# A change to a kernel

A Trainium2 kernel in raw Bass. Each change is traced through the code before it is run; then its result is given, and at the end why.

## The inputs

From the reference program:

~~~python
kernel_name = 'mk_perceiver_d2_seqx_r4_f7acd6'
~~~

The reference program's inputs, by name, type and shape:

~~~text
x: float32 [2, 256, 256]
ctx_1024: float32 [2, 4096, 256]
L0_xattn_Wq: float32 [256, 256]
L0_xattn_bq: float32 [256]
L0_xattn_Wk: float32 [256, 256]
L0_xattn_bk: float32 [256]
L0_attn_Wq: float32 [256, 256]
L0_attn_bq: float32 [256]
L0_attn_Wk: float32 [256, 256]
L0_attn_bk: float32 [256]
L0_attn_Wv: float32 [256, 256]
L0_attn_bv: float32 [256]
L0_attn_Wo: float32 [256, 256]
L0_attn_bo: float32 [256]
L0_attn_beta: float32 [1]
L0_ffn_cn_w1: float32 [256, 256]
L0_ffn_cn_b1: float32 [256]
L0_ffn_cn_w2: float32 [256, 128]
L0_ffn_cn_b2: float32 [128]
L0_ffn_cn_w3: float32 [128, 64]
L0_ffn_cn_b3: float32 [64]
L0_ffn_cn_w4: float32 [64, 1]
L0_ffn_cn_b4: float32 [1]
L0_ffn_gc_w1: float32 [256, 128]
L0_ffn_gc_b1: float32 [128]
L0_ffn_gc_w2: float32 [128, 64]
L0_ffn_gc_b2: float32 [64]
L0_ffn_gc_w3: float32 [64, 1]
L0_ffn_gc_b3: float32 [1]
L0_ffn_adaptive_range: float32 [1]
L1_xattn_Wq: float32 [256, 256]
L1_xattn_bq: float32 [256]
L1_xattn_Wk: float32 [256, 256]
L1_xattn_bk: float32 [256]
L1_xattn_Wv: float32 [256, 256]
L1_xattn_bv: float32 [256]
L1_attn_Q: float32 [16, 64, 256]
L1_attn_K: float32 [16, 64, 256]
L1_attn_VO: float32 [16, 256, 256]
L1_ffn_in_proj_w: float32 [768, 256]
L1_ffn_in_proj_b: float32 [768]
L1_ffn_out_proj_w: float32 [256, 256]
L1_ffn_out_proj_b: float32 [256]
L1_ffn_ln1_g: float32 [256]
L1_ffn_ln1_b: float32 [256]
L1_ffn_ln2_g: float32 [256]
L1_ffn_ln2_b: float32 [256]
L1_ffn_wg: float32 [256, 8]
L1_ffn_w1: float32 [8, 256, 1024]
L1_ffn_b1: float32 [8, 1024]
L1_ffn_w2: float32 [8, 1024, 256]
L1_ffn_b2: float32 [8, 256]
~~~

## The kernel

This version passes the check below. Parts that the changes do not touch are left out, as marked.

~~~python
from contextlib import ExitStack
from itertools import chain
import math
import numpy as np
import concourse.bass as bass
from concourse import mybir
ALU = mybir.AluOpType
ACT = mybir.ActivationFunctionType
AX = mybir.AxisListType
F32 = mybir.dt.float32
F16 = mybir.dt.float16
U32 = mybir.dt.uint32
P = 128
B, SEQ, D = 2, 256, 256
N = B * SEQ
NT = N // P
DC = D // P
# ... lines 18 to 32 left out
H2, D2 = 64, 4
# ... lines 34 to 40 left out
COL = {n: i for i, n in enumerate(COLS)}
# ... lines 42 to 59 left out
PE, ACTE, DVE = range(3)
# ... lines 61 to 101 left out
def side_steps(engine, L, half, steps):
    for which in range(2):
        for _ in range(SIDE_AT[L][which][engine].count(half)):
# ... lines 105 to 116 left out
def build(nc, x, ctx, consts, cols, w_x, w_a, w_ao, b_a, w_f1, w_f2, w_f3, w_f4, w_g1, w_g2, w_g3, w_y, w_yv, b_yv,
          w_l, w_vo, w_in, w_out, rows6, w_gate, w_e1, b_e1, w_e2, b_e2, consts6, out):
    with ExitStack() as stack:
# ... lines 120 to 122 left out
        def s(name):
            if name not in sems:
                sems[name] = stack.enter_context(nc.semaphore(name))
            return sems[name]
        ps = stack.enter_context(nc.psum_tensor("ps", [P, 8, 512], F32))
# ... lines 128 to 134 left out
        X = sb("X", [P, NT, D])
# ... lines 136 to 139 left out
        ident, tri, tris = const[:, 0, :], const[:, 1, :], const[:, 2, :]
# ... lines 141 to 154 left out
        S = arena[:, 0:SRING * CH].rearrange("p (n k) -> p n k", n=SRING)
# ... lines 156 to 159 left out
        xnT = work[:, 2560:3072].rearrange("p (c n) -> p c n", c=DC)
# ... lines 161 to 166 left out
        F2 = work[:, 0:2048].rearrange("p (t f) -> p t f", t=2)
        qk2 = [work[:, 3072:3584], work[:, 2048:2560]]
        v2 = work[:, 3584:4096].rearrange("p (t d) -> p t d", t=2)
        t2 = work[:, 2560:3072]
        s2 = sb("s2", [P, P])
# ... lines 172 to 175 left out
        xnT_of = lambda what, b: in_chunks(fX[b]) if what in "fy" else xnT
        qT_of = lambda what, b: in_chunks(fA[b]) if what == "y" else qT
        h1, h2, h3 = [in_chunks(a) for a in fA], fB, [a[0:64, 0:SEQ] for a in fA]
        th, cpl, tw = fB, fB, h1
# ... lines 180 to 187 left out
        wf1 = cut(2816, (DC, D))
# ... lines 189 to 233 left out
        id16 = s2[:, 0:64].bitcast(F16)
# ... lines 235 to 249 left out
        def queries_times_keys(engine, j):
            q = qkv[:, j:NT:2, 0:256].unsqueeze(2).broadcast_to([P, 2, 2, D])
            k = qkv[:, j:NT:2, 256:512].unsqueeze(1).broadcast_to([P, 2, 2, D])
            return engine.tensor_tensor(prods[j].rearrange("p (l m d) -> p l m d", l=2, m=2), q, k, ALU.mult)
        block = stack.enter_context(nc.Block())
        @block.sync
        def _(sp):
            sp.dma_start(X[:, 0:2, :], x_tiles[:, 0:2]).then_inc(s("x_in0"), 16)
# ... lines 258 to 266 left out
            for g in range(NG):
# ... lines 268 to 273 left out
                if g == 1:
                    sp.dma_start(X[:, 2:4, :], x_tiles[:, 2:4]).then_inc(s("x_in1"), 16)
# ... lines 276 to 279 left out
                if g == 6:
                    for dst, src in ((wf1, w_f1), (wf2, w_f2), (wf3, w_f3), (wg1, w_g1),
# ... lines 282 to 336 left out
            for b in range(B):
                sp.wait_ge(s("x_final"), b + 1)
                sp.dma_start(out_tiles[:, 2 * b:2 * b + 2], X[:, 2 * b:2 * b + 2, :]).then_inc(s("stored"), 16)
            sp.wait_ge(s("stored"), 16 * B)
        @block.tensor
        def _(pe):
            def keep_busy(n, to):
                o = ones[:, :].bitcast(F16)
                for _ in range(n):
                    pe.matmul(ps[:, to, 0:SEQ], o[:, 0:P], o, start=True, stop=True, skip_group_check=True)
# ... lines 347 to 353 left out
                        mm = pe.transpose(ps[:, side_banks(what, b)[0], (c * 2 + t) * P:(c * 2 + t + 1) * P],
                                          xn_of(what, b)[:, t, c * P:(c + 1) * P], ident)
                mm.then_inc(s("xn_turned"), 1)
            def project(what, b):
                k = (what == "y") * B + b
                b0, b1, b2 = side_banks(what)
                xnT, qT = xnT_of(what, b), qT_of(what, b)
                yield
                yield
                turn_norm(what, b)
                yield
                pe.wait_ge(s("xnT"), NORM[what, b] + 1)
                pe.wait_ge(s("wx_in"), 16 if what == "x" else 32)
                for e in range(DC):
                    for c in range(DC):
                        mm = pe.matmul(ps[:, b1, e * SEQ:(e + 1) * SEQ], wx[:, 0, c, e * P:(e + 1) * P], xnT[:, c, :],
                                       start=(c == 0), stop=(c == DC - 1))
                mm.then_inc(s("px_q"), 1)
                yield
                pe.wait_ge(s("qT"), k + 1)
                bk = COL[what + "_bk0"]
                for t in range(2):
                    for e in range(DC):
                        pe.matmul(ps[:, b0, t:t + 1], qT[:, e, t * P:(t + 1) * P], col[:, bk + e:bk + e + 1],
                                  start=(e == 0), stop=(e == DC - 1))
                for c in range(DC):
                    for e in range(DC):
                        mm = pe.matmul(ps[:, b2, c * SEQ:(c + 1) * SEQ], wx[:, 1, e, c * P:(c + 1) * P], qT[:, e, :],
                                       start=(e == 0), stop=(e == DC - 1))
                mm.then_inc(s("px_qt"), 1)
                yield
            def linear_attention(b):
                b0, b1, b2 = side_banks("a", b)
                yield
                yield
                turn_norm("a", b)
                yield
                pe.wait_ge(s("xnT"), NORM["a", b] + 1)
                pe.wait_ge(s("wa_in"), 48)
                lhs = lambda t, c: xnT[:, c, t * P:(t + 1) * P]
                for t in range(2):
                    for c in range(DC):
                        pe.matmul(ps[:, b1, t * D:(t + 1) * D], lhs(t, c), wa[:, c, 512:768], start=(c == 0), stop=(c == DC - 1))
                for t in range(2):
                    for c in range(DC):
                        mm = pe.matmul(ps[:, b0 if t == 0 else b2, :], lhs(t, c), wa[:, c, 0:512],
                                       start=(c == 0), stop=(c == DC - 1))
                    mm.then_inc(s("a_qkv"), 1)
                    yield
                for _ in range(LA_WAIT):
# ... lines 404 to 421 stand in the diff
                mm.then_inc(s("a_oT_ps"), 1)
                yield
                pe.wait_ge(s("a_oT"), b + 1)
                for t in range(2):
                    for c in range(DC):
                        mm = pe.matmul(ps[:, b1, t * D:(t + 1) * D], t2[:, (c * 2 + t) * P:(c * 2 + t + 1) * P], wao[:, c, :],
                                       start=(c == 0), stop=(c == DC - 1))
                mm.then_inc(s("a_out"), 1)
                yield
            def feed_forward(b):
                xnT = xnT_of("f", b)
                yield
                yield
                turn_norm("f", b)
                yield
                pe.wait_ge(s("xnT"), NORM["f", b] + 1)
                pe.wait_ge(s("wf_in"), 112)
                for i in range(CYCLES):
                    n = b * CYCLES + i
                    if i:
                        pe.wait_ge(s("f_x"), n)
                    for m in range(2):
# ... lines 444 to 458 stand in the diff
                        pe.wait_ge(s("f_gs"), 3 * b + 1)
                        pe.matmul(ps[0:64, 7, 1:2], wg2, g1s, start=True, stop=True).then_inc(s("f_g"), 1)
                    yield
                    pe.wait_ge(s("f_h2"), n + 1)
                    pe.matmul(ps[0:64, 3, SEQ:2 * SEQ], wf3, h2[b], start=True, stop=True).then_inc(s("f_3"), 1)
                    if i == 0:
                        pe.wait_ge(s("f_gs"), 3 * b + 2)
                        pe.wait_ge(s("wrep"), 2)
                        pe.matmul(ps[:, 7, 2:3], wg3, g2s[0:64, :], start=True, stop=True).then_inc(s("f_g"), 1)
                    yield
                    pe.wait_ge(s("f_h3"), n + 1)
                    if i == 0:
                        pe.wait_ge(s("f_gs"), 3 * b + 3)
                    pe.matmul(ps[:, 7, SEQ:2 * SEQ], wf4, h3[b], start=True, stop=True).then_inc(s("f_4"), 1)
                    yield
                    yield
                pe.wait_ge(s("f_x"), (b + 1) * CYCLES)
                for t in range(2):
                    for c in range(DC):
                        mm = pe.transpose(ps[:, 2, (t * 2 + c) * P:(t * 2 + c + 1) * P], xnT[:, c, t * P:(t + 1) * P], ident)
                mm.then_inc(s("f_back"), 1)
                yield
            def prep(g):
                pe.wait_ge(s("ctx_hi"), g + 1)
                pe.wait_ge(s("ctx_lo"), g + 1)
                if g >= 1:
                    pe.wait_ge(s("ctT_hi"), g)
                    pe.wait_ge(s("ctT_lo"), g)
                for h in range(2):
                    to = ps[:, 2 + h, :].bitcast(F16).rearrange("p (t c k) -> p t c k", t=KT, c=DC)
                    for t in range(KT):
                        for c in range(DC):
                            mm = pe.transpose(to[:, t, c, :], CN[:, g * KT + t, h, c * P:(c + 1) * P],
                                              ident16[:, :])
                mm.then_inc(s("ctT_ps"), 1)
            def scores(L, u, c, midway):
                n, b = L * NJ + u * NCH + c, u // 2
                if c == 0 and u % 2 == 0:
                    pe.wait_ge(s("qt_lo"), B * L + b + 1)
                    pe.wait_ge(s("qt_hi"), B * L + b + 1)
                if L == 0:
                    g = b * NCH + c
                    if g < PE_TURNS:
                        pe.wait_ge(s("ctT_hi"), g + 1)
                        pe.wait_ge(s("ctT_lo"), g + 1)
                    elif u % 2 == 0:
                        pe.wait_ge(s("ctT_in%d" % (g % 2)), 16 * ((g - PE_TURNS) // 2 + 1))
                if n >= 2:
                    pe.wait_ge(s("score_copied"), n - 1)
                if c == 1 and u % 2 == 0 and L * NU + u:
# ... lines 509 to 583 left out
            def low_rank_attention():
                for b in range(B):
                    pe.wait_ge(s("xnT"), NORM["l", b] + 1)
                    for j in range(H5 // 2):
# ... lines 588 to 591 left out
                        for i in range(2):
                            for c in range(DC):
                                for k, (wh, xh) in enumerate(((0, 0), (0, 1), (1, 0))):
                                    mm = pe.matmul(ps[:, n % 4, i * SEQ:(i + 1) * SEQ], wl[:, j, wh, (2 * c + i) * P:(2 * c + i + 1) * P],
                                                   xT5[:, xh, c, b * SEQ:(b + 1) * SEQ], start=(c == 0 and k == 0),
# ... lines 597 to 600 left out
                def scores5(i):
# ... lines 602 to 604 left out
                    for p in range(2):
                        j, t = in_step(i, p)
                        for n, (qh, kh) in enumerate(((0, 0), (0, 1), (1, 0))):
                            for e in range(2):
                                r = slice(64 * e, 64 * e + 64)
                                mm = pe.matmul(ps[:, e, p * SEQ:(p + 1) * SEQ],
                                               QK5[r, qh, j, 0, b * SEQ + t * P:b * SEQ + (t + 1) * P],
                                               QK5[r, kh, j, 1, b * SEQ:(b + 1) * SEQ], start=(n == 0), stop=(n == 2))
# ... lines 613 to 623 left out
                def mix5(i):
# ... lines 625 to 628 left out
                    for d in range(DC):
                        n = 0
                        for u in range(2):
                            pu = slice(u * SEQ, (u + 1) * SEQ)
                            for xh, pt in ((0, pth), (1, pth), (0, ptl)):
                                mm = pe.matmul(ps[:, 4 + i % 2, d * SEQ:(d + 1) * SEQ], xl5[b][:, xh, u, d * P:(d + 1) * P],
# ... lines 635 to 740 left out
            def experts():
# ... lines 742 to 762 left out
                for g in range(E6 // 2):
                    to = ps[:, 2 + g, 0:SEQ].bitcast(F16)
# ... lines 765 to 791 left out
                def down(g):
# ... lines 793 to 797 left out
                    for half in range(2):
                        pe.wait_ge(s("m_hT"), 2 * g + 1 + half)
                        for f in range(half * FC // 2, (half + 1) * FC // 2):
# ... lines 801 to 828 left out
            for _ in range(4):
                next(first)
            prep(0)
            for _ in first:
                pass
            side0, attention1 = chain(linear_attention(0), feed_forward(0), project("y", 0)), linear_attention(1)
            attend(0, (project("x", 1), side0))
            between(PE, side0, attention1)
            side1, entry = chain(feed_forward(1), project("y", 1)), enter_low_rank()
            attend(1, (side1, entry))
            for _ in entry:
                pass
            low_rank_attention()
            last_attention()
            experts()
        @block.scalar
        def _(act):
            def project(what, b):
                k = (what == "y") * B + b
                yield
                yield
                yield
                yield
                act.wait_ge(s("px_qt"), k + 1)
                if k >= 2:
                    act.wait_ge(s("score"), (b + 1) * 2 * NCH)
                act.activation(qtl[:, 0, :, b * SEQ:(b + 1) * SEQ], bank(7, a=DC), ACT.Copy).then_inc(s("qt_hi"), 1)
                yield
            def linear_attention(b):
                yield
                yield
                yield
                yield
                for t in range(2):
                    yield
                    act.wait_ge(s("a_sub"), 2 * b + t + 1)
                    act.activation(qk2[t], qk2[t], ACT.Exp, scale=becol).then_inc(s("a_exp"), 1)
                for _ in range(LA_WAIT - 1):
                    yield
                for t in range(2):
                    yield
                    yield
                    yield
                act.wait_ge(s("a_oT_ps"), b + 1)
                act.activation(t2, ps[:, side_banks("a", b)[0], :], ACT.Copy).then_inc(s("a_oT"), 1)
                yield
                yield
            def feed_forward(b):
                yield
                yield
# ... lines 879 to 892 stand in the diff
                    yield
                    act.wait_ge(s("f_2"), n + 1)
                    act.activation(h2[b], ps[:, 3, 0:SEQ], ACT.Gelu, bias=C("cn_b2")).then_inc(s("f_h2"), 1)
                    if i == 0:
                        act.wait_ge(s("f_g"), 3 * b + 2)
                        act.activation(g2s[0:64, :], ps[0:64, 7, 1:2], ACT.Gelu, bias=C("gc_b2", 64)).then_inc(s("f_gs"), 1)
                    yield
                    act.wait_ge(s("f_3"), n + 1)
                    act.activation(h3[b], ps[0:64, 3, SEQ:2 * SEQ], ACT.Gelu, bias=C("cn_b3", 64)).then_inc(s("f_h3"), 1)
                    if i == 0:
                        act.wait_ge(s("f_g"), 3 * b + 3)
                        if b:
                            act.wait_ge(s("f_cA"), b)
                        act.activation(tg, ps[:, 7, 2:3], ACT.Tanh, bias=b3h, scale=0.5).then_inc(s("f_gs"), 1)
                    yield
                    act.wait_ge(s("f_4"), n + 1)
                    if n >= 1:
                        act.wait_ge(s("f_x"), n)
                    act.activation(th[b], ps[:, 7, SEQ:2 * SEQ], ACT.Tanh, bias=b4h, scale=0.5).then_inc(s("f_th"), 1)
                    yield
                    yield
                yield
            def cut_hi(g):
                act.wait_ge(s("ctx_in%d" % (g % 2)), 16 * (g // 2 + 1))
                act.activation(CN[:, g * KT:(g + 1) * KT, 0, :], stage[:, g % 2], ACT.Copy).then_inc(s("ctx_hi"), 1)
            def prep_out(g):
                act.wait_ge(s("ctT_ps"), g + 1)
                act.activation(CT[:, g * KT:(g + 1) * KT, 0], ps[:, 2, :].bitcast(F16).rearrange("p (t c k) -> p t c k", t=KT, c=DC),
                               ACT.Copy).then_inc(s("ctT_hi"), 1)
            def exp(L, u, c):
                j = L * NJ + u * NCH + c
                if c == 0:
                    act.wait_ge(s("ebias"), L * NU + u + 1)
                    act.wait_ge(s("score_copied"), L * NJ + (u + 1) * NCH)
                act.activation(S[:, j % SRING, :], S[:, j % SRING, :], ACT.Exp, bias=ebias[:, u:u + 1],
                               scale=SCALES[L], accum_out=ls[:, u, c:c + 1]).then_inc(s("exp"), 1)
            def pt_hi(L, u, c):
                j = L * NJ + u * NCH + c
                act.wait_ge(s("pt"), j + 1)
                if j >= PRING:
                    act.wait_ge(s("av"), j - PRING + 1)
                act.activation(PH[j % PRING], ps[:, 4 + j % 2, :], ACT.Copy).then_inc(s("pt_hi"), 1)
            def score_copy(L, u, c):
                n = L * NJ + u * NCH + c
                act.wait_ge(s("score"), n + 1)
                if n >= SRING:
                    act.wait_ge(s("pt"), n - SRING + 1)
                act.activation(S[:, n % SRING, :], ps[:, n % 2, :], ACT.Copy).then_inc(s("score_copied"), 1)
            def attend(L, side_of):
                order = ORDER
# ... lines 943 to 960 left out
            def xT_hi(b):
                act.wait_ge(s("xn_turned"), NORM["l", b] + 1)
                act.activation(xT5[:, 0, :, b * SEQ:(b + 1) * SEQ], bank(side_banks("l", b)[0], a=DC), ACT.Copy).then_inc(s("l_xT_hi"), 1)
# ... lines 964 to 973 left out
            def low_rank_attention():
# ... lines 975 to 980 left out
                for b in range(B):
                    cols = slice(b * SEQ, (b + 1) * SEQ)
# ... lines 983 to 991 left out
                def exp5(i):
# ... lines 993 to 995 left out
                    for t in range(2):
                        act.activation(P5[:, i % 2, t, :], ps[:, i % 2, t * SEQ:(t + 1) * SEQ], ACT.Exp, bias=nb5[:, i % 2, t:t + 1],
# ... lines 998 to 1028 left out
            def last_part():
# ... lines 1030 to 1040 left out
                    else:
                        for k in range(2):
                            act.activation(y1[:, 0, k:NT:2, :], x0[:, k:NT:2, :], ACT.Copy).then_inc(s("m_y1_hi"), 1)
                act.wait_ge(s("m_sub8"), 1)
                act.activation(e8, e8, ACT.Exp).then_inc(s("m_exp8"), 1)
                act.wait_ge(s("m_dis_ps"), 1)
                act.activation(disT[:, 0, :], ps[:, 0, :], ACT.Copy).then_inc(s("m_dis"), 1)
                for g in (0, 2):
                    act.wait_ge(s("m_ST_ps"), g + 1)
                    act.activation(ST[:, g, :], ps[:, 2 + g, 0:SEQ].bitcast(F16), ACT.Copy).then_inc(s("m_ST"), 1)
                for g in range(E6 // 2):
                    act.wait_ge(s("m_h_ps"), g + 1)
                    if g >= 2:
                        act.wait_ge(s("m_hT_ps"), g - 1)
                    act.activation(hh[g % 2][:, 0:512], ps[:, 0, :], ACT.Copy).then_inc(s("m_h"), 1)
                    if g:
                        y_hi(g - 1)
                y_hi(E6 // 2 - 1)
            C = lambda name, n=P: col[0:n, COL[name]:COL[name] + 1]
            act.wait_ge(s("const_in"), 32)
            act.activation(becol, C("beta"), ACT.Exp).then_inc(s("becol"), 1)
            act.wait_ge(s("becol"), 1)
            act.wait_ge(s("halves"), 1)
            cut_hi(0)
            cut_hi(1)
            prep_out(0)
            for _ in project("x", 0):
                pass
            side0, attention1 = chain(linear_attention(0), feed_forward(0), project("y", 0)), linear_attention(1)
            attend(0, (project("x", 1), side0))
            between(ACTE, side0, attention1)
            side1, entry = chain(feed_forward(1), project("y", 1)), enter_low_rank()
            attend(1, (side1, entry))
            for _ in entry:
                pass
            low_rank_attention()
            last_part()
        @block.gpsimd
        def _(pool):
            def layernorm(what, b):
                pool.wait_ge(s("var"), NORM[what, b] + 1)
                nh = col[:, COL["neghalf"]:COL["neghalf"] + 1].broadcast_to([P, 2])
                pool.tensor_tensor(rstd[:, :], mv[:, :, 1], nh, ALU.pow).then_inc(s("rstd"), 1)
            def linear_attention(b):
                layernorm("a", b)
                pool.wait_ge(s("xn"), NORM["a", b] + 1)
                pool.wait_ge(s("wa_in"), 48)
                xs = X[:, 2 * b:2 * b + 2, :]
                pool.tensor_tensor(xs, xs, ba[:, 768:1024].unsqueeze(1).broadcast_to([P, 2, D]), ALU.add).then_inc(s("x_bo"), 1)
                for t in range(2):
                    n = 2 * b + t
# ... lines 1092 to 1100 stand in the diff
                layernorm("x", b)
            for g in range(POOL_CUTS, NG):
                pool.wait_ge(s("ctx_in%d" % (g % 2)), 16 * (g // 2 + 1))
                pool.wait_ge(s("ctx_hi"), g + 1)
                if g == POOL_CUTS:
                    pool.wait_ge(s("ctx_lo"), g)
                pool.tensor_tensor(CN[:, g * KT:(g + 1) * KT, 1, :], stage[:, g % 2], CN[:, g * KT:(g + 1) * KT, 0, :],
                                   ALU.subtract).then_inc(s("ctx_lo"), 1)
            linear_attention(0)
            layernorm("f", 0)
            linear_attention(1)
            if Y0_AT > 1:
                layernorm("y", 0)
            layernorm("f", 1)
            layernorm("y", 1)
            layernorm("l", 0)
            for j in range(H5 // 2):
                pool.wait_ge(s("wl_hi"), j + 1)
                pool.tensor_tensor(wl[:, j, 1], wl_stage[:, j], wl[:, j, 0], ALU.subtract).then_inc(s("wl_lo"), 1)
            layernorm("l", 1)
            for h in range(H5):
                pool.wait_ge(s("vo_hi"), h + 1)
                pool.tensor_tensor(vo[:, h, 1], vo_stage[:, h % 4], vo[:, h, 0], ALU.subtract).then_inc(s("vo_lo"), 1)
            nh = col[:, COL["neghalf"]:COL["neghalf"] + 1].broadcast_to([P, 2])
            def biases(k, tiles):
                w = [P, tiles.stop - tiles.start, D]
                pool.wait_ge(s("w6_in"), 16 * 14)
                pool.wait_ge(s("xn_turned"), NORM["m", k] + 1)
                pool.tensor_tensor(x0[:, tiles, :], x0[:, tiles, :], b6o.unsqueeze(1).broadcast_to(w), ALU.add).then_inc(s("x_bo"), 1)
                pool.tensor_tensor(X[:, tiles, :], X[:, tiles, :], ln2b.unsqueeze(1).broadcast_to(w), ALU.add).then_inc(s("x_beta"), 1)
            layernorm("m", 0)
            biases(0, slice(0, 2))
            layernorm("m", 1)
            biases(1, slice(2, 3))
            pool.wait_ge(s("m_qkv0"), 6)
            queries_times_keys(pool, 0).then_inc(s("m_prod"), 1)
            layernorm("m", 2)
            for k, pair in enumerate((slice(0, NT, 2), slice(1, NT, 2), slice(0, 2), slice(2, 4))):
                pool.wait_ge(s("m_var"), k + 1)
                pool.tensor_tensor(rstd4[:, pair], mv4[:, pair, 1], nh, ALU.pow).then_inc(s("m_rstd"), 1)
                if k == 0:
                    biases(2, slice(3, 4))
        @block.vector
        def _(dve):
            steps = [0]
            def link(ins):
                steps[0] += 1
                ins.then_inc(s("dve_chain"), 1)
                dve.wait_ge(s("dve_chain"), steps[0])
            told = {}
            def publish(ins, name):
                told[name] = told.get(name, 0) + 1
                ins.then_inc(s(name), 1)
                dve.wait_ge(s(name), told[name])
            C = lambda name, n=P: col[0:n, COL[name]:COL[name] + 1]
            def layernorm(what, b, to=None, tiles=None):
# ... lines 1157 to 1161 left out
                for t, x in enumerate(tiles):
                    last = dve.bn_stats(bst[:, t, :], X[:, x, :])
# ... lines 1164 to 1172 left out
                for t, x in enumerate(tiles):
                    last = dve.tensor_scalar(to[:, t, :], X[:, x, :], mv[:, t, 0:1], rstd[:, t:t + 1],
                                             ALU.subtract, ALU.mult)
                last.then_inc(s("xn"), 1)
            def turned(what, b):
                k = NORM[what, b]
                dve.wait_ge(s("xn_turned"), k + 1)
                dve.tensor_copy(xnT_of(what, b), bank(side_banks(what, b)[0], a=DC)).then_inc(s("xnT"), 1)
            def project(what, b):
                k = (what == "y") * B + b
                b0, b1, b2 = side_banks(what)
                qT = qT_of(what, b)
                yield from layernorm(what, b)
                yield
                turned(what, b)
                yield
                dve.wait_ge(s("px_q"), k + 1)
                if k >= 1:
                    dve.wait_ge(s("px_qt"), k)
                for e in range(DC):
                    last = dve.tensor_scalar(qT[:, e, :], ps[:, b1, e * SEQ:(e + 1) * SEQ], C("%s_bq%d" % (what, e)), None, ALU.add)
                last.then_inc(s("qT"), 1)
                yield
                dve.wait_ge(s("px_qt"), k + 1)
                r = slice(2 * b, 2 * b + 2)
                if k >= 2:
                    dve.wait_ge(s("exp"), (b + 1) * 2 * NCH)
                link(dve.tensor_copy(rq[:, r], ps[:, b0, 0:2]))
                dve.tensor_scalar(rqs[:, r], rq[:, r], SCALES[k // 2], SHIFT, ALU.mult, ALU.add)
                dve.wait_ge(s("qt_hi"), k + 1)
                dve.tensor_tensor(qtl[:, 1, :, b * SEQ:(b + 1) * SEQ], bank(b2, a=DC), qtl[:, 0, :, b * SEQ:(b + 1) * SEQ],
                                  ALU.subtract).then_inc(s("qt_lo"), 1)
                yield
            def linear_attention(b):
                b0, b1, b2 = side_banks("a", b)
                dve.wait_ge(s("wa_in"), 48)
                yield from layernorm("a", b)
                yield
                turned("a", b)
                yield
                heads4 = lambda t: qk2[t].rearrange("p (g d) -> p g d", d=D2)
                for t in range(2):
                    n = 2 * b + t
                    dve.wait_ge(s("a_qkv"), n + 1)
                    dve.tensor_tensor(v2[:, t, :], ps[:, b1, t * D:(t + 1) * D], ba[:, 512:768], ALU.add)
                    link(dve.tensor_tensor(qk2[t], ps[:, b0 if t == 0 else b2, :], ba[:, 0:512], ALU.add))
                    yield
                    if n:
                        dve.wait_ge(s("a_sub"), n)
                    link(dve.tensor_reduce(s2[:, :], heads4(t), AX.X, ALU.max))
                    publish(dve.tensor_tensor(heads4(t), heads4(t), s2[:, :].unsqueeze(2).broadcast_to([P, P, D2]), ALU.subtract), "a_sub")
                yield
                for t in range(2):
                    dve.wait_ge(s("a_exp"), 2 * b + t + 1)
                    keys, ksum = heads4(t)[:, H2:2 * H2, :], s2[:, 0:H2]
                    link(dve.tensor_reduce(ksum, keys, AX.X, ALU.add))
                    link(dve.reciprocal(ksum, ksum))
                    publish(dve.tensor_tensor(keys, keys, ksum.unsqueeze(2).broadcast_to([P, H2, D2]), ALU.mult), "a_soft")
                    yield
                for _ in range(LA_WAIT - 3):
# ... lines 1233 to 1254 stand in the diff
                xs = X[:, 2 * b:2 * b + 2, :]
                dve.wait_ge(s("x_bo"), b + 1)
                link(dve.tensor_tensor(xs, xs, bank(b1, a=2), ALU.add))
                yield
            def feed_forward(b):
                xnT = xnT_of("f", b)
                dve.wait_ge(s("wf_in"), 112)
                if b == 0:
                    dve.tensor_copy(wf4, w41[:, 0:1].broadcast_to([64, P])).then_inc(s("wrep"), 1)
                    dve.tensor_copy(wg3, w41[:, 1:2].broadcast_to([64, P])).then_inc(s("wrep"), 1)
                yield from layernorm("f", b)
                yield
                turned("f", b)
                dve.wait_ge(s("xnT"), NORM["f", b] + 1)
                dve.tensor_reduce(gsum, xnT, AX.X, ALU.add).then_inc(s("f_sum"), 1)
                yield
                for i in range(CYCLES):
                    n = b * CYCLES + i
                    for _ in range(4):
                        yield
                    if i == 0:
                        dve.wait_ge(s("f_gs"), 3 * b + 3)
                        dve.tensor_scalar(cA, tg, cA7, 0.1, ALU.mult, ALU.add).then_inc(s("f_cA"), 1)
                        dve.wait_ge(s("f_cA"), b + 1)
                    dve.wait_ge(s("f_th"), n + 1)
                    link(dve.tensor_scalar(cpl[b], th[b], cB, cA, ALU.mult, ALU.add))
                    dve.scalar_tensor_tensor(tw[b][:, 0, :], xnT[:, 1, :], C("sgn0"), cpl[b], ALU.mult, ALU.mult)
                    link(dve.scalar_tensor_tensor(tw[b][:, 1, :], xnT[:, 0, :], C("sgn1"), cpl[b], ALU.mult, ALU.mult))
                    publish(dve.tensor_tensor(xnT, xnT, tw[b], ALU.add), "f_x")
                    yield
                dve.wait_ge(s("f_back"), b + 1)
                xs = X[:, 2 * b:2 * b + 2, :]
                link(dve.tensor_tensor(xs, xs, bank(2, a=2), ALU.add))
                yield
            def cut_lo(g):
                if g >= POOL_CUTS:
                    return
                dve.wait_ge(s("ctx_in%d" % (g % 2)), 16 * (g // 2 + 1))
                dve.wait_ge(s("ctx_hi"), g + 1)
                dve.tensor_tensor(CN[:, g * KT:(g + 1) * KT, 1, :], stage[:, g % 2], CN[:, g * KT:(g + 1) * KT, 0, :],
                                  ALU.subtract).then_inc(s("ctx_lo"), 1)
            def prep_out(g):
                dve.wait_ge(s("ctT_ps"), g + 1)
                dve.tensor_copy(CT[:, g * KT:(g + 1) * KT, 1].rearrange("p t c k -> p t (c k)").bitcast(U32),
                                ps[:, 3, :].bitcast(U32).rearrange("p (t k) -> p t k", t=KT)).then_inc(s("ctT_lo"), 1)
            def score_max(L, u, c):
                n = L * NJ + u * NCH + c
                dve.wait_ge(s("score_copied"), n + 1)
                dve.tensor_reduce(mx[:, u, c:c + 1], S[:, n % SRING, :], AX.X, ALU.max).then_inc(s("score_max"), 1)
                if c < NCH - 1:
                    return
                dve.wait_ge(s("score_max"), n + 1)
                link(dve.tensor_reduce(mrow[:, u:u + 1], mx[:, u, :], AX.X, ALU.max))
                link(dve.tensor_scalar(negb[:, u:u + 1], mrow[:, u:u + 1], rq[:, u:u + 1], -SCALES[L], ALU.add, ALU.mult))
# ... lines 1309 to 1315 left out
            def finish(L, u):
                dve.wait_ge(s("exp"), L * NJ + (u + 1) * NCH)
                link(dve.tensor_reduce(lsum[:, u:u + 1], ls[:, u, :], AX.X, ALU.add))
                link(dve.reciprocal(rl[:, u:u + 1], lsum[:, u:u + 1]))
                dve.wait_ge(s("av"), L * NJ + (u + 1) * NCH)
                if L == 0:
                    xs = X[:, u, :]
                    link(dve.scalar_tensor_tensor(xs, ps[:, acc_bank(u), 0:D], rl[:, u:u + 1], xs, ALU.mult, ALU.add))
                    publish(dve.scalar_tensor_tensor(xs, ps[:, acc_bank(u), D:2 * D], rl[:, u:u + 1], xs, ALU.mult, ALU.add), "acc_free")
                else:
                    if u:
                        dve.wait_ge(s("y_onT_ps"), u)
                    link(dve.tensor_scalar(on, ps[:, acc_bank(u), 0:D], rl[:, u:u + 1], None, ALU.mult))
                    dve.scalar_tensor_tensor(on, ps[:, acc_bank(u), D:2 * D], rl[:, u:u + 1], on, ALU.mult, ALU.add).then_inc(s("y_on"), 1)
# ... lines 1330 to 1332 left out
            def finish_v(u):
                dve.wait_ge(s("y_v"), u + 1)
                dve.wait_ge(s("wyv_in"), 32)
                xs = X[:, u, :]
                link(dve.tensor_tensor(xs, xs, ps[:, 6, D:2 * D], ALU.add))
                publish(dve.tensor_tensor(xs, xs, byv, ALU.add), "acc_free")
# ... lines 1339 to 1365 left out
            def x_turned(b):
                dve.wait_ge(s("l_xT_hi"), b + 1)
                cols = slice(b * SEQ, (b + 1) * SEQ)
                dve.tensor_tensor(xT5[:, 1, :, cols], bank(side_banks("l", b)[0], a=DC), xT5[:, 0, :, cols], ALU.subtract)\
                    .then_inc(s("xnT"), 1)
# ... lines 1371 to 1378 left out
            def low_rank_attention():
# ... lines 1380 to 1382 left out
                for b in range(B):
                    cols = slice(b * SEQ, (b + 1) * SEQ)
# ... lines 1385 to 1392 left out
                def max5(i):
                    dve.wait_ge(s("l_score%d" % (i % 2)), i // 2 + 1)
                    for t in range(2):
                        dve.tensor_scalar(neg5[:, i % 2, t, :], ps[:, i % 2, t * SEQ:(t + 1) * SEQ], -1.0 / 16, 3.0e38, ALU.mult, ALU.min,
# ... lines 1397 to 1401 left out
                def norm5(i):
                    dve.wait_ge(s("l_exp"), 2 * i + 2)
                    link(dve.reciprocal(l5[:, i % 2, :], l5[:, i % 2, :]))
                    for t in range(2):
                        o = dve.tensor_scalar(P5[:, i % 2, t, :], P5[:, i % 2, t, :], l5[:, i % 2, t:t + 1], 1024.0, ALU.mult, ALU.mult)
                    o.then_inc(s("l_norm"), 1)
                def leave(b, tiles, done):
                    dve.wait_ge(s("l_vo"), done)
                    xs = X[:, 2 * b + tiles.start:2 * b + tiles.stop, :]
                    publish(dve.scalar_tensor_tensor(xs, bank(6 + b, a=2)[:, tiles, :], 1.0 / (1024 * VO_SCALE), xs, ALU.mult, ALU.add), "x5")
# ... lines 1412 to 1470 left out
            def scores6(j):
                link(dve.tensor_reduce(sc[:, j].rearrange("p l m h -> p (l m h)"), prods[j].rearrange("p (g d) -> p g d", d=HD6),
                                       AX.X, ALU.add))
                both = smx[:, j].unsqueeze(2).broadcast_to([P, 2, 2, H6])
                link(dve.tensor_tensor(smx[:, j], sc[:, j, :, 0, :], sc[:, j, :, 1, :], ALU.max))
                publish(dve.tensor_tensor(sc[:, j], sc[:, j], both, ALU.subtract), "m_sub")
            def values6(j):
                both = smx[:, j].unsqueeze(2).broadcast_to([P, 2, 2, H6])
# ... lines 1479 to 1481 left out
                link(dve.tensor_tensor(sc[:, j], sc[:, j], both, ALU.mult))
                part = prods[j][:, 0:512].rearrange("p (l d) -> p l d", l=2)
                for m in range(2):
                    a = sc[:, j, :, m, :].unsqueeze(3).broadcast_to([P, 2, H6, HD6])
                    v = qkv[:, 2 * m + j, 512:768].rearrange("p (h d) -> p h d", h=H6).unsqueeze(1).broadcast_to([P, 2, H6, HD6])
                    to = o6[:, j:NT:2, :] if m == 0 else part
                    o = dve.tensor_tensor(to.rearrange("p l (h d) -> p l h d", h=H6), a, v, ALU.mult)
                link(o)
                publish(dve.tensor_tensor(o6[:, j:NT:2, :], o6[:, j:NT:2, :], part, ALU.add), "m_o")
# ... lines 1491 to 1505 left out
            def norm_apply(a, k, tiles, g, to, beta):
                for t in tiles:
                    o = dve.scalar_tensor_tensor(a[:, t, :], a[:, t, :], mv4[:, t, 0:1], g, ALU.subtract, ALU.mult)
# ... lines 1509 to 1511 left out
                for t in tiles:
                    o = dve.scalar_tensor_tensor(to[:, t, :], a[:, t, :], rstd4[:, t:t + 1], beta(t), ALU.mult, ALU.add)
                yield o
            def last_attention():
# ... lines 1516 to 1521 left out
                publish(next(first_norm), "m_y1")
# ... lines 1523 to 1526 left out
                publish(next(second_norm), "m_y1")
            def experts():
# ... lines 1529 to 1532 left out
                by_e = lambda a: a.unsqueeze(2).broadcast_to([P, NT, E6])
                by_t = lambda a: a.unsqueeze(1).broadcast_to([P, NT, E6])
                link(dve.tensor_copy(lg, ps[:, 6, 0:NT * E6].rearrange("p (t e) -> p t e", t=NT)))
                link(dve.tensor_reduce(m8, lg, AX.X, ALU.max))
                dve.tensor_tensor(e8, lg, by_e(m8), ALU.subtract).then_inc(s("m_sub8"), 1)
                link(dve.tensor_tensor(t8, lg, by_e(m8), ALU.is_equal))
                link(dve.tensor_tensor(t8, t8, by_t(rev), ALU.mult))
                link(dve.tensor_reduce(mw, t8, AX.X, ALU.max))
                publish(dve.tensor_tensor(oh, t8, by_e(mw), ALU.is_equal), "m_oh")
                link(dve.tensor_tensor(u8, oh, by_t(e64), ALU.mult))
                link(dve.tensor_reduce(head, u8, AX.X, ALU.add))
                dve.wait_ge(s("m_cum"), 1)
                link(dve.tensor_tensor(t8, ps[:, 7, 0:NT * E6].rearrange("p (t e) -> p t e", t=NT), oh, ALU.mult))
                link(dve.tensor_reduce(slot, t8, AX.X, ALU.add))
                dve.tensor_scalar(over, slot, float(CAP), 4096.0, ALU.is_ge, ALU.mult)
# ... lines 1548 to 1552 left out
                link(dve.tensor_reduce(gate, e8, AX.X, ALU.add))
# ... lines 1554 to 1557 left out
                for g in (1, 3):
                    dve.wait_ge(s("m_ST_ps"), g + 1)
                    dve.wait_ge(s("m_ST"), g)
                    dve.tensor_copy(ST[:, g, :].bitcast(U32), ps[:, 2 + g, 0:SEQ].bitcast(U32)).then_inc(s("m_ST"), 1)
# ... lines 1562 to 1568 left out
                def hT_out(g):
                    dve.wait_ge(s("m_hT_ps"), g + 1)
                    for f in range(2):
                        bias = b1c[:, 2 * g:2 * g + 2, 4 * f:4 * f + 4].rearrange("p e f -> p f e").unsqueeze(3)\
                            .broadcast_to([P, 4, 2, 64])
                        dve.tensor_tensor(hT[g % 2][:, 4 * f:4 * f + 4, :].rearrange("p f (e n) -> p f e n", e=2),
                                          ps[:, 2 + f, :].rearrange("p (f e n) -> p f e n", f=4, e=2), bias, ALU.add)\
                            .then_inc(s("m_hT"), 1)
                def y_out(g):
                    dve.wait_ge(s("m_y_ps"), g + 1)
                    publish(dve.tensor_tensor(ys, ps[:, 4, 0:D], b2r[:, g, :], ALU.add), "m_ys")
# ... lines 1580 to 1587 left out
                for b in range(B):
                    dve.wait_ge(s("m_comb"), b + 1)
                    tiles = (2 * b, 2 * b + 1)
                    for t in tiles:
                        o = dve.scalar_tensor_tensor(x0[:, t, :], ps[:, 6 + b, (t % 2) * D:(t % 2 + 1) * D], gate[:, t:t + 1],
                                                     x0[:, t, :], ALU.mult, ALU.add)
# ... lines 1594 to 1596 left out
                for b in range(B):
                    last_norm = norm_apply(x0, 2 + b, (2 * b, 2 * b + 1), ln2g, X, lambda t: X[:, t, :])
# ... lines 1599 to 1603 left out
            dve.tensor_scalar(b4h, C("cn_b4"), 0.5, None, ALU.mult)
            dve.tensor_scalar(cA7, C("ar"), 0.7, None, ALU.mult)
            dve.tensor_scalar(cB, C("ar"), 0.3, None, ALU.mult)
            dve.tensor_scalar(b3h, C("gc_b3"), 0.5, None, ALU.mult).then_inc(s("halves"), 1)
# ... lines 1608 to 1628 left out
def lay_out(x, ctx_1024, **w):
# ... lines 1630 to 1635 left out
    rep = lambda v: np.broadcast_to(v, (P,))
# ... lines 1637 to 1662 left out
    a["consts6"] = np.broadcast_to(cat([np.arange(512), 8 - np.arange(8), CAP * np.arange(8)]).astype(np.float32), (P, 528))
    return {n: np.ascontiguousarray(v) for n, v in a.items()}
def kernel(**inputs):
# ... lines 1666 to 1673 left out
    return r.results[0]["out"].reshape(B, SEQ, D)
~~~

## The check

Each version is built for the chip and then run in the instruction-level simulator with its race detector on. The run must end, and the outputs must be finite and agree with the reference within bounds. A version can fail by a data race, a semaphore race, a deadlock, NaN or inf, wrong values, a read of memory that it has not written, or a refusal by the build. The simulator fills memory that was never written with NaN and refuses most reads of bytes that still belong to an earlier tile.

## Change 1, to the kernel above

~~~diff
--- before.py
+++ after.py
@@ -404,18 +404,16 @@
                     yield
                 for t in range(2):
                     pe.wait_ge(s("a_F"), 2 * b + t + 1)
-                    if t:
-                        pe.wait_ge(s("a_o"), 2 * b + 1)
                     for i, (o, f) in enumerate(((ps[:, b0, :], lambda r: F2[:, r, 0:512]), (ps[:, b1, :], lambda r: F2[:, r, 512:1024]),
                                                 (ps[:, b2, 0:D], lambda r: qk2[r][:, D:2 * D]))):
                         if t:
+                            pe.wait_ge(s("a_o"), 8 * b + i + 1)
                             pe.matmul(o, ones[:, :], f(0), start=True, stop=False)
-                        mm = pe.matmul(o, tri, f(t), start=(t == 0), stop=True)
-                    mm.then_inc(s("a_cum"), 1)
-                    yield
-                    yield
-                    yield
-                pe.wait_ge(s("a_o"), 2 * b + 2)
+                        pe.matmul(o, tri, f(t), start=(t == 0), stop=True).then_inc(s("a_cum"), 1)
+                    yield
+                    yield
+                    yield
+                pe.wait_ge(s("a_o"), 8 * b + 8)
                 for c in range(DC):
                     for t in range(2):
                         mm = pe.transpose(ps[:, b0, (c * 2 + t) * P:(c * 2 + t + 1) * P], v2[:, t, c * P:(c + 1) * P], ident)
@@ -444,15 +442,15 @@
                         for c in range(DC):
                             mm = pe.matmul(ps[:, 2, m * SEQ:(m + 1) * SEQ], wf1[:, c, m * P:(m + 1) * P], xnT[:, c, :],
                                            start=(c == 0), stop=(c == DC - 1))
-                    mm.then_inc(s("f_1"), 1)
+                        mm.then_inc(s("f_1"), 1)
                     if i == 0:
                         pe.wait_ge(s("f_sum"), b + 1)
                         for c in range(DC):
                             mm = pe.matmul(ps[:, 7, 0:1], wg1[:, c, :], gsum[:, c:c + 1], start=(c == 0), stop=(c == DC - 1))
                         mm.then_inc(s("f_g"), 1)
                     yield
-                    pe.wait_ge(s("f_h1"), n + 1)
                     for c in range(2):
+                        pe.wait_ge(s("f_h1"), 2 * n + c + 1)
                         mm = pe.matmul(ps[:, 3, 0:SEQ], wf2[:, c, :], h1[b][:, c, :], start=(c == 0), stop=(c == 1))
                     mm.then_inc(s("f_2"), 1)
                     if i == 0:
@@ -879,14 +877,13 @@
                 yield
                 for i in range(CYCLES):
                     n = b * CYCLES + i
-                    act.wait_ge(s("f_1"), n + 1)
                     if n >= 1:
                         act.wait_ge(s("f_2"), n)
                     if i == 0:
-                        act.wait_ge(s("a_cum"), 2 * b + 2)
+                        act.wait_ge(s("a_cum"), 6 * b + 6)
                     for m in range(2):
-                        o = act.activation(h1[b][:, m, :], ps[:, 2, m * SEQ:(m + 1) * SEQ], ACT.Gelu, bias=C("cn_b1_%d" % m))
-                    o.then_inc(s("f_h1"), 1)
+                        act.wait_ge(s("f_1"), 2 * n + m + 1)
+                        act.activation(h1[b][:, m, :], ps[:, 2, m * SEQ:(m + 1) * SEQ], ACT.Gelu, bias=C("cn_b1_%d" % m)).then_inc(s("f_h1"), 1)
                     if i == 0:
                         act.wait_ge(s("f_g"), 3 * b + 1)
                         act.activation(g1s, ps[:, 7, 0:1], ACT.Gelu, bias=C("gc_b1"), scale=1.0 / SEQ).then_inc(s("f_gs"), 1)
@@ -1092,9 +1089,9 @@
                     if b and t == Y0_AT:
                         layernorm("y", 0)
                     pool.wait_ge(s("a_soft"), n + 1)
-                    f4 = F2[:, t, :].rearrange("p (h a d) -> p h a d", a=D2, d=D2)
-                    k4 = qk2[t][:, D:2 * D].rearrange("p (h a) -> p h a", a=D2).unsqueeze(3).broadcast_to([P, H2, D2, D2])
-                    v4 = v2[:, t, :].rearrange("p (h d) -> p h d", d=D2).unsqueeze(2).broadcast_to([P, H2, D2, D2])
+                    f4 = F2[:, t, :].rearrange("p (h d a) -> p h d a", a=D2, d=D2)
+                    k4 = qk2[t][:, D:2 * D].rearrange("p (h a) -> p h a", a=D2).unsqueeze(2).broadcast_to([P, H2, D2, D2])
+                    v4 = v2[:, t, :].rearrange("p (h d) -> p h d", d=D2).unsqueeze(3).broadcast_to([P, H2, D2, D2])
                     pool.tensor_tensor(f4, k4, v4, ALU.mult).then_inc(s("a_F"), 1)
             pool.wait_ge(s("const_in"), 32)
             for b in range(B):
@@ -1233,22 +1230,21 @@
                     yield
                 for t in range(2):
                     n = 2 * b + t
-                    dve.wait_ge(s("a_cum"), n + 1)
                     q4 = qk2[t][:, 0:D].rearrange("p (h a) -> p h a", a=D2)
-                    t4 = t2.rearrange("p (h a d) -> p h a d", a=D2, d=D2)
+                    t4 = t2.rearrange("p (h d a) -> p h d a", a=D2, d=D2)
                     for half in range(2):
                         hs = slice(half * 32, half * 32 + 32)
-                        cum = ps[:, (b0, b1)[half], :].rearrange("p (h a d) -> p h a d", a=D2, d=D2)
-                        link(dve.tensor_tensor(t4, cum, q4[:, hs, :].unsqueeze(3).broadcast_to([P, 32, D2, D2]), ALU.mult))
-                        link(dve.tensor_reduce(v2[:, t, half * P:(half + 1) * P].rearrange("p (h d) -> p h d", d=D2),
-                                               t2.rearrange("p (h a d) -> p h d a", a=D2, d=D2), AX.X, ALU.add))
+                        cum = ps[:, (b0, b1)[half], :].rearrange("p (h d a) -> p h d a", a=D2, d=D2)
+                        dve.wait_ge(s("a_cum"), 3 * n + half + 1)
+                        publish(dve.tensor_tensor(t4, cum, q4[:, hs, :].unsqueeze(2).broadcast_to([P, 32, D2, D2]), ALU.mult), "a_o")
+                        link(dve.tensor_reduce(v2[:, t, half * P:(half + 1) * P], t2.rearrange("p (g a) -> p g a", a=D2), AX.X, ALU.add))
                         yield
-                    link(dve.tensor_tensor(t2[:, 0:D], ps[:, b2, 0:D], qk2[t][:, 0:D], ALU.mult))
+                    dve.wait_ge(s("a_cum"), 3 * n + 3)
+                    publish(dve.tensor_tensor(t2[:, 0:D], ps[:, b2, 0:D], qk2[t][:, 0:D], ALU.mult), "a_o")
                     link(dve.tensor_reduce(s2[:, 0:H2], t2[:, 0:D].rearrange("p (h a) -> p h a", a=D2), AX.X, ALU.add))
                     link(dve.reciprocal(s2[:, 0:H2], s2[:, 0:H2]))
                     v3 = v2[:, t, :].rearrange("p (h d) -> p h d", d=D2)
-                    dve.tensor_tensor(v3, v3, s2[:, 0:H2].unsqueeze(2).broadcast_to([P, H2, D2]), ALU.mult)\
-                        .then_inc(s("a_o"), 1)
+                    publish(dve.tensor_tensor(v3, v3, s2[:, 0:H2].unsqueeze(2).broadcast_to([P, H2, D2]), ALU.mult), "a_o")
                     yield
                 yield
                 dve.wait_ge(s("a_out"), b + 1)
~~~

### Trace

1. The hunks, in order.
 - PE, linear attention. The `a_o` wait moves inside the loop over three outputs (banks b0, b1, b2), `a_cum` rises once per output, and the final wait becomes `8 * b + 8`.
 - PE, feed forward. `f_1` rises once per m (bank 2, columns m*256 to m*256+255), and `f_h1` is awaited once per c.
 - ACT, feed forward. `f_1` is awaited per m, `f_h1` rises per m, and the `a_cum` threshold becomes `6 * b + 6`.
 - Pool. The order inside F2 changes from (h a d) to (h d a).
 - DVE, linear attention. The views take the new order, `a_cum` is awaited per output, and `a_o` is published four times per t.

2. `a_cum` count. Each t gives three increments, one per output. For b=0, t=0 the values are 1, 2, 3, and for t=1 they are 4, 5, 6. For b=1 they run from 7 to 12. DVE waits at `3 * n + half + 1` and `3 * n + 3`: n=0 gives 1, 2, 3; n=1 gives 4, 5, 6; n=3 gives 10, 11, 12. ACT waits for 6 and 12, which is the last matmul of each b. Every printed count agrees.

3. `a_o` count. DVE publishes half 0, half 1, the denominator product and the final scaling, so t=0 ends at 8b+4 and t=1 at 8b+8. For t=1, PE waits for 8b+1 before writing b0, 8b+2 before b1, and 8b+3 before b2. Each value is the completion of the DVE multiply that read that bank for t=0. The last wait, 8b+8, covers the final scaling of v2 before the transposes. `told` counts each name separately and each publish waits on its own value, so only ordered DVE increments feed this semaphore.

4. Can DVE reading b0 meet PE in the same bank? After `a_cum` 3n+1, PE goes to b1 and then b2 while DVE reads b0. These are handled as separate outputs. The return of PE to b0 at t=1 is held by 8b+1. The transposes into b0 are held by 8b+8. No two engines meet in one bank here.

5. t2 and v2 on DVE. The multiply writes t2 and is published, so the wait precedes the `tensor_reduce` that reads t2. The reduce is linked, so the next multiply cannot overwrite t2 early. The write to `v2[:, t, ...]` follows Pool's read of v2: `a_F` rises after Pool's multiply, PE waits for `a_F` at 2b+t+1, and DVE waits for the `a_cum` that follows. ACT writes t2 only after `a_oT_ps`, which follows 8b+8. These orders hold.

6. F2 in the second b. Pool overwrites F2[:, 0] after `a_soft` reaches 3. DVE publishes that value after it has finished b=0, which required `a_cum` 6, so PE's reads of F2 are over.

7. The new layout. F2 at (h, d, a) holds k[h,a]*v[h,d], with k unsqueezed at axis 2 and v at axis 3. Columns 0:512 hold heads 0 to 31, 16 values each. DVE multiplies cum (h d a) by q[h,a] broadcast over d. The reduce views t2 as 128 groups of 4 and sums over a, giving (h d) in order, 128 values into `v2[:, t, half * P:(half + 1) * P]`. The values equal those of the old order. The operands are SBUF on Pool, and one PSUM plus one SBUF input on DVE, which is legal.

8. `f_1` and `f_h1` counts. For n=0, PE raises `f_1` to 1 after m=0 and to 2 after m=1; ACT waits for 1, then 2. For n=1 the values are 3 and 4. `f_h1` rises the same way, and PE waits for `2 * n + c + 1`, matching the slice `h1[b][:, c, :]` that it reads. Overwriting h1 is still held by `f_2` at n. The counts and data dependencies agree, and no cycle appears: PE issues both m groups before it first waits on `f_h1`.

9. Is bank 2 shared by two engines at once? PE for n=0: the two matmuls of m=0 write `ps[:, 2, 0:256]`, the second raising `f_1` to 1. PE then issues m=1, which writes `ps[:, 2, 256:512]`, with no wait between. ACT, at `act.wait_ge(s("f_1"), 2 * n + m + 1)` with m=0, is released at 1 and reads `ps[:, 2, 0:256]` across all 128 partitions. A bank holds 512 fp32 per partition, so both halves are one bank and all four quadrants coincide.

10. Does any other wait separate them? The ACT waits in front are `f_2` at n (the previous cycle), `a_cum` at 6b+6 for i=0, and `f_1` at 2n+1. None follows the m=1 matmuls. On the PE side, the only wait in the cycle is `f_x` at n, ahead of m=0, which covers the previous cycle's reads. The former single increment after m=1 supplied this order, and the diff removes it. The Trainium skill, page "PSUM — Partial Sum Buffer", states that a TensorE write and a ScalarE read in the same bank and quadrant at the same time raise `PSUM_COLLISION` even on disjoint columns, with wrong data for the reader, and that the guard must be by bank and quadrant.

11. Could timing hide it? From n=1 on, the older ACT waits are already met when f_1 rises: `f_2` at n precedes PE's m=0. ACT is therefore free to start Gelu on the first half just as PE streams two matmuls of 256 columns into the second half. Other ACT work may delay a particular trip, but nothing enforces the delay on any of the 2*CYCLES trips. The neighbouring code respects this bank rule: each use of bank 7 by PE waits on `f_gs`, and the second half of bank 3 waits on `f_h2`.

12. Forecast. The linear attention part should hold in counts, banks and layout, as far as the printed lines show; `side_banks` and possible further users of `a_o` or `a_cum` are in left-out lines. The fault met first is in the feed forward: an unordered ACT read and PE write in PSUM bank 2 in every cycle. The race detector should report it as a bank conflict before any value is compared.

Verdict before the run: it fails with a data race (chance of passing: 7 in 100).

### Result

The version failed with a data race.

~~~text
PsumBankConflict: PSUM bank conflict (core 0): Activation READ(ps) and the earlier PE WRITE(ps) both use PSUM bank 2, partitions 0-31, and nothing orders them: the earlier instruction is PE instruction #685 and engine Activation is only synchronized with PE instructions through #683.
Prior Instruction I-1108 :  PE Matmult out=[dt.float32@ps_set+1280:[[4096, 128], [1, 256]]] in=[dt.float32@arena_set+5888:[[8192, 128], [1, 256]], dt.float32@wts_set+3200:[[4224, 128], [1, 128]]] start_tensor_calc=False stop_tensor_calc=True tile_size=(128, 128) tile_position=(0, 0)  update:S[f_1]++1
Current Instruction I-4443 : ACT Activation wait:S[f_1]>=1 out=[dt.float32@wts_set+2048:[[4224, 128], [1, 256]]] in=[dt.float32@ps_set+1024:[[4096, 128], [1, 256]], dt.float32@col_set+8:[[21, 128], [1, 1]], 1, 0] func=ActivationFunctionType.Gelu  update:S[f_h1]++1
~~~

## Trying a fix

Steps 9 and 10 found this. PE #685, offset 1280 = 2*512 + 256, is the last m=1 matmul; ACT I-4443 reads offset 1024 after `f_1` >= 1, ordered only through #683, the end of m=0. ACT must wait for both halves of bank 2.

~~~diff
--- before.py
+++ after.py
@@ -882,6 +882,6 @@
                     if i == 0:
                         act.wait_ge(s("a_cum"), 6 * b + 6)
+                    act.wait_ge(s("f_1"), 2 * n + 2)
                     for m in range(2):
-                        act.wait_ge(s("f_1"), 2 * n + m + 1)
                         act.activation(h1[b][:, m, :], ps[:, 2, m * SEQ:(m + 1) * SEQ], ACT.Gelu, bias=C("cn_b1_%d" % m)).then_inc(s("f_h1"), 1)
                     if i == 0:
~~~

At `2 * n + 2` both halves of bank 2 are written before either Gelu, and the next cycle's writes still follow `f_x`. PE raises both counts before it waits on `f_h1`, so no cycle forms. The split `f_h1` remains: PE writes bank 3 while ACT reads bank 2. The remaining risk is a fault in the linear attention or in a left-out line that this report hid; its printed counts and banks agree. Chance of passing: 88 in 100.

The patched version passed the check.

The run confirms that waiting for both `f_1` counts closes the bank 2 conflict, and the check found no second fault behind it; the patched version was not run on a chip. The patch cures the fault. It gives up the overlap of the first Gelu with the m=1 matmuls, so the split of `f_1` now serves one wait; the split of `f_h1` stays. No other printed place needs mending.

## Why change 1 failed

The deciding rule is to guard PSUM by bank and quadrant, whatever columns each engine uses; it is in the message and in the Trainium skill's page "PSUM — Partial Sum Buffer". The passing kernel raised `f_1` once, after both groups, which protected these lines. By that page an overlap on a chip raises `PSUM_COLLISION` with wrong data for the reader, so a chip is exposed to harm; not run there.

The trace in hindsight. Steps 9 and 10 decided it. Step 10's "the only wait in the cycle is `f_x` at n" is false: PE also waits on `f_h1`, `f_h2` and `f_h3`, and at i=0 on `f_sum`, `f_gs` and `wrep`, though all after m=1; `f_x` is awaited only for i>0. Step 11's "each use of bank 7 by PE waits on `f_gs`" is false: the `wg1` matmul waits on `f_sum`, and the `wf4` matmul for i>0 only on `f_h3`. Steps 4 and 6 rest partly on left-out lines, `side_banks` and the DVE main sequence. The patched version keeps the `a_cum`, `a_o` and new F2 layout, which settles those doubts for the simulator check.

To carry over. When one semaphore increment after several matmul groups is split into one per group, check whether the released reader or writer on another engine still shares a PSUM bank and quadrant with the next group's write, whatever columns each uses.
